# A change to a kernel

A Trainium2 kernel in raw Bass. Each change is traced through the code before it is run; then its result is given, and at the end why.

## The inputs

From the reference program:

~~~python
kernel_name = 'mk_conv_attn_hybrid_d4_conv_nhwc768_r4_3de461'
~~~

The reference program's inputs, by name, type and shape:

~~~text
x: float32 [4, 48, 48, 192]
L0_conv_rope_cos: float32 [2304, 12]
L0_conv_rope_sin: float32 [2304, 12]
L0_conv_Wq: float32 [96, 192]
L0_conv_Wk: float32 [96, 192]
L0_conv_Wv: float32 [96, 192]
L0_conv_q_bias: float32 [96]
L0_conv_v_bias: float32 [96]
L0_conv_Wp: float32 [192, 96]
L0_conv_bp: float32 [192]
L1_conv_w1: complex64 [4, 48, 48]
L1_conv_b1: complex64 [4, 48]
L1_conv_w2: complex64 [4, 48, 48]
L1_conv_b2: complex64 [4, 48]
L1_conv_Wb: float32 [192, 192]
L1_conv_bb: float32 [192]
L2_attn_Wq: float32 [192, 192]
L2_attn_bq: float32 [192]
L2_attn_Wk: float32 [192, 192]
L2_attn_bk: float32 [192]
L2_attn_Wv: float32 [192, 192]
L2_attn_bv: float32 [192]
L2_attn_Wc: float32 [192, 192]
L2_attn_bc: float32 [192]
L2_ffn_switch_w: float32 [192, 8]
L2_ffn_switch_b: float32 [8]
L2_ffn_w1: float32 [8, 192, 768]
L2_ffn_b1: float32 [8, 768]
L2_ffn_w2: float32 [8, 768, 192]
L2_ffn_b2: float32 [8, 192]
L3_attn_Wq: float32 [192, 192]
L3_attn_bq: float32 [192]
L3_attn_Wk: float32 [192, 192]
L3_attn_bk: float32 [192]
L3_attn_Wv: float32 [192, 192]
L3_attn_bv: float32 [192]
L3_ffn_weight: float32 [192, 192]
~~~

## The kernel

This version passes the check below. Parts that the changes do not touch are left out, as marked.

~~~python
import concourse.bass as bass
from concourse import mybir
from contextlib import ExitStack
F32, BF16, I32 = mybir.dt.float32, mybir.dt.bfloat16, mybir.dt.int32
ALU = mybir.AluOpType
ACT = mybir.ActivationFunctionType
X = mybir.AxisListType.X
P = 128
def allocators(nc, ctx, stage):
    ctx.enter_context(nc.cleanup_on_exit())
    def sb(name, shape, dtype):
        return ctx.enter_context(nc.sbuf_tensor(f"{stage}_{name}", shape, dtype))
    def ps(name, shape, dtype):
        return ctx.enter_context(nc.psum_tensor(f"{stage}_{name}", shape, dtype))
# ... lines 15 to 22 stand in the diff
        self.TILES = N // P
        self.CHUNKS = 6
        self.W = N // self.CHUNKS
        self.TPC = self.TILES // self.CHUNKS
        self.TURNS = 2 * self.CHUNKS
        HC = self.HC
        self.group_mean, self.identity = group_mean, identity
# ... lines 30 to 48 left out
    def each_image(self, eng, body):
        with eng.Fori(0, self.images // 2 - 1) as pair:
            for i in range(2):
                for c in range(self.CHUNKS):
                    body(pair * 2 + i, i, c, 2)
# ... lines 54 to 56 left out
    def load(self, sp, b, i, image, first=False):
# ... lines 58 to 60 left out
    def transposes(self, pe, b, i, c, first=False):
# ... lines 62 to 64 left out
        for half in range(2):
# ... lines 66 to 68 left out
            for k in range(self.TPC):
                last = nc.tensor.transpose(self.turned[half][0:HC, k * P:(k + 1) * P],
                                           self.x_in[i][:, c * self.TPC + k, half * HC:(half + 1) * HC],
                                           self.identity[:, :])
            last.then_inc(self.tr_full, 1)
    def copies(self, act, b, i, c, read=None, read_count=0):
        if read is not None and c == 0:
            act.wait_ge(read, read_count)
        for half in range(2):
            act.wait_ge(self.tr_full, b * self.TURNS + 2 * c + half + 1)
            self.nc.scalar.copy(self.xn[i][0:self.HC, half, c * self.W:(c + 1) * self.W],
# ... lines 80 to 125 left out
def rope_projections(nc, x, w_qkv, rotation, cos, sin, group_mean, ident, q_parts, k_parts, v_rows, heads, eps):
    images, N, C = x.shape
    HC = C // 2
    D = cos.shape[0]
    d = D // heads
    with ExitStack() as ctx:
        sb, ps, sem = allocators(nc, ctx, "rope")
        identity = sb("identity", [P, P], F32)
# ... lines 134 to 137 left out
        gn = GroupNorm(nc, sb, ps, sem, images, N, C, mean_matrix, identity)
        CH, W, TPC = gn.CHUNKS, gn.W, gn.TPC
# ... lines 140 to 155 left out
        def _(sp):
# ... lines 157 to 161 left out
            def body(b, i, c, following):
# ... lines 163 to 167 left out
                done = parts_out[c % 2]
                sp.dma_start(q_parts[b, 0:3, :, chunk].rearrange("s p n -> p s n"), parts[c % 2][:, 0, :, :]).then_inc(done, 16)
                sp.dma_start(q_parts[b, 3:5, :, chunk].rearrange("s p n -> p s n"), parts[c % 2][:, 0, 0:2, :]).then_inc(done, 16)
                sp.dma_start(k_parts[b, :, :, chunk].rearrange("s p n -> p s n"), parts[c % 2][:, 1, :, :]).then_inc(done, 16)
# ... lines 172 to 189 left out
        def _(pe):
            def body(b, i, c, following):
# ... lines 192 to 203 left out
                for t in range(TPC):
                    at = c * W + t * P
                    nc.tensor.matmul(v_bank[:, t, :], xn[:, 0, at:at + P], w[:, 0, 2, :], start=True, stop=False)
                    done = nc.tensor.matmul(v_bank[:, t, :], xn[0:HC, 1, at:at + P], w[0:HC, 1, 2, :],
                                            start=False, stop=True)
                done.then_inc(v_full, 1)
# ... lines 210 to 216 left out
                for r in range(2):
                    done = nc.tensor.matmul(rot_bank[0:D, r, 0:W], swap[:, :], linear[c % 2][:, r, :], start=True, stop=True)
                done.then_inc(rot_full, 1)
# ... lines 220 to 230 left out
        def _(act):
            def body(b, i, c, following):
                k = b * CH + c
                act.wait_ge(split_done, b * CH + max(c - 1, 0))
                for r in range(2):
                    act.wait_ge(qk_full, k * 2 + r + 1)
                    nc.scalar.copy(linear[c % 2][:, r, :], qk_bank[r][0:D, 0:W]).then_inc(qk_copied, 1)
# ... lines 238 to 254 left out
        def _(dve):
            def body(b, i, c, following):
# ... lines 257 to 265 left out
                nc.vector.tensor_tensor(turned_part[:, :, :], rot_bank[0:D, :, 0:W],
                                        sin_sb[:, chunk].unsqueeze(1).to_broadcast(both), ALU.mult).then_inc(rot_used, 1)
                nc.vector.tensor_tensor(value, value, cos_sb[:, chunk].unsqueeze(1).to_broadcast(both), ALU.mult)
# ... lines 269 to 291 left out
def split_terms(nc, dve, parts, value, rest):
    nc.vector.tensor_copy(parts[0], value)
    dve.drain()
    nc.vector.tensor_tensor(rest, value, parts[0], ALU.subtract)
    dve.drain()
    nc.vector.tensor_copy(parts[1], rest)
    dve.drain()
    return nc.vector.tensor_tensor(parts[2], rest, parts[1], ALU.subtract)
def softmax_heads(nc, q_parts, k_parts, q_runs, k_runs, v_rows, ident, m_rows, out_rows, N, d, scale):
    n_heads = v_rows.shape[0]
    heads = q_parts.shape[2] // d
    K = sum(n for _, n in q_runs) * d
    RUNS = len(q_runs)
    TILES = N // P
    THIRD = N // 3
    QC = THIRD // 2
    VC = THIRD // 4
    STEPS = 3 * TILES
    GROUP = 4
    PIECES = 3
    PT = TILES // PIECES
# ... lines 313 to 321 stand in the diff
        k_piece = [sb(f"k_piece{i}", [K + 3, PT * P], BF16) for i in range(PIECES)]
        v_piece = [sb(f"v_piece{i}", [P, PT, 32], F32) for i in range(PIECES)]
        q_next = [sb(f"q_next{i}", [K, N], BF16) for i in range(2)]
        k_next = [sb(f"k_next{i}", [K, N], BF16) for i in range(2)]
        probs = [sb(f"probs{i}", [P, THIRD], F32) for i in range(4)]
# ... lines 327 to 346 stand in the diff
        block = ctx.enter_context(nc.Block())
        def load_terms(eng, to, parts, runs, h, at, n, loaded):
            row = 0
            for slot, count in runs:
                eng.dma_start(to[row:row + count * d, 0:n],
                              parts[h // heads, slot:slot + count, bass.ds(h % heads * d, d), at:at + n])\
# ... lines 353 to 355 left out
        def _(sp):
            sp.dma_start(identity[:, :], ident).then_inc(ident_in, 16)
            def load_q(h, i):
                load_terms(sp, q_third[i], q_parts, q_runs, h, i * THIRD, THIRD, q_in[i])
            def load_kv(h, i):
                load_terms(sp, k_piece[i], k_parts, k_runs, h, i * PT * P, PT * P, kv_in[i])
                sp.dma_start(v_piece[i][:, :, :], v_rows[h, :, i * PT:(i + 1) * PT, :]).then_inc(kv_in[i], 16)
            def maxes_to_rows(h):
                sp.wait_ge(terms_ready, h + 1)
                sp.dma_start(m_rows[h, :, :].rearrange("t (j c) -> j t c", c=P), max_terms[:, :, :]).then_inc(maxes_out, 16)
            def load_maxes(h, i):
                sp.wait_ge(maxes_out, (h + 1) * 16)
                sp.dma_start(q_third[i][K:K + 3, :], m_rows[h, :, i * THIRD:(i + 1) * THIRD]).then_inc(maxes_in[i], 16)
# ... lines 369 to 374 left out
            with sp.Fori(0, n_heads - 1) as h:
                for i in range(2):
                    sp.wait_ge(scored, h * STEPS + (i + 1) * TILES)
                    load_q(h + 1, i)
                for i in range(PIECES - 1):
                    sp.wait_ge(valued, h * STEPS + 2 * TILES + (i + 1) * PT)
                    load_kv(h + 1, i)
                    if i == 0:
                        maxes_to_rows(h + 1)
                        for third in range(2):
                            load_maxes(h + 1, third)
                sp.wait_ge(scored, (h + 1) * STEPS)
                load_q(h + 1, 2)
                load_maxes(h + 1, 2)
                sp.wait_ge(valued, (h + 1) * STEPS)
                load_kv(h + 1, PIECES - 1)
        @block.gpsimd
        def _(pool):
            def load_next(h, i):
# ... lines 394 to 400 stand in the diff
                    if g == 0:
# ... lines 402 to 416 stand in the diff
                for i in range(2):
                    head(pair * 2 + i, i, 3)
            for following in range(3, -1, -1):
                head(n_heads - 1 - following, 1 - following % 2, following)
# ... lines 421 to 442 stand in the diff
                    pe.wait_ge(maxes_in[third], (h + 1) * 16)
                if third == 0 and t % PT == 0:
# ... lines 445 to 450 stand in the diff
                        last = nc.tensor.matmul(scores[n % 2][32 * g:32 * g + 32, c, 0:QC], k_piece[t // PT][:, at:at + 32],
                                                q_third[third][:, c * QC:(c + 1) * QC], start=True, stop=True)
                last.then_inc(scored, 1)
            def value(h, n):
# ... lines 455 to 463 stand in the diff
            def exponentials(h, i, following):
                done = 0
                def maxima(n):
                    nonlocal done
# ... lines 468 to 486 stand in the diff
                    maxima(2 * n + 1)
                if following:
                    score(h + 1, 0)
                value(h, STEPS - 2)
                value(h, STEPS - 1)
# ... lines 492 to 505 stand in the diff
        def _(dve):
# ... lines 507 to 530 stand in the diff
        def _(act):
# ... lines 532 to 539 stand in the diff
                    if n >= 4:
                        act.wait_ge(valued, h * STEPS + n - 3)
                    else:
# ... lines 543 to 557 stand in the diff
    CH = 6
    W = N // CH
    TPC = W // P
    S = expand.shape[1]
    SW = N // S
    SPC = S // CH
    with ExitStack() as ctx:
        sb, ps, sem = allocators(nc, ctx, "attn_out")
        w = sb("w_out", [D + 1, C], F32)
        copy_rows = sb("copy_rows", [heads * S, S, D], F32)
        rows = [sb(f"rows{i}", [D + 1, N], F32) for i in range(2)]
        totals, inverse = ([sb(f"{n}{i}", [heads * S, SW], F32) for i in range(2)] for n in ("totals", "inverse"))
        residual = [sb(f"residual{i}", [P, TPC, C], F32) for i in range(2)]
        result = [sb(f"result{i}", [P, TPC, C], F32) for i in range(2)]
# ... lines 572 to 581 left out
        def each_image(eng, body):
            with eng.Fori(0, images // 2 - 1) as pair:
                for i in range(2):
                    body(pair * 2 + i, i, True)
# ... lines 586 to 597 left out
        def _(pool):
            for i in range(2):
                nc.gpsimd.memset(rows[i][D:D + 1, :], 1.0).then_inc(ones_row, 1)
                pool.wait_ge(ones_row, i + 1)
            def load_rows(b, i):
                pool.dma_start(totals[i][:, :], head_rows[bass.ds(b * heads, heads), d, :].rearrange("h (s c) -> h s c", s=S)).then_inc(rows_in[i], 16)
                for h in range(heads):
                    pool.dma_start(rows[i][h * d:(h + 1) * d, :], head_rows[b * heads + h, 0:d, :]).then_inc(rows_in[i], 16)
# ... lines 606 to 636 left out
        def _(dve):
# ... lines 638 to 646 left out
            def image(b, i, following):
                for c in range(CH):
                    dve.wait_ge(spread, b * CH + c + 1)
                    part = rows[i][0:D, c * W:(c + 1) * W]
                    nc.vector.tensor_tensor(part, part, spread_bank[c % 2][0:D, 0:W], ALU.mult).then_inc(scaled, 1)
# ... lines 652 to 659 left out
        def _(act):
            with act.Fori(0, images) as b:
                for c in range(CH):
                    act.wait_ge(added, b * CH + c + 1)
                    act.dma_start(tokens(y, b, c), result[c % 2][:, :, :]).then_inc(stored[c % 2], 16)
            for i in range(2):
                act.wait_ge(stored[i], images * (CH // 2) * 16)
def fourier_front(nc, x, w_bias, group_mean, ident, row_dft, y, spectrum, eps):
    images, N, C = x.shape
    HC = C // 2
    TWO, OUT = row_dft.shape
    with ExitStack() as ctx:
        sb, ps, sem = allocators(nc, ctx, "fft_front")
        identity = sb("identity", [P, P], F32)
# ... lines 674 to 676 left out
        gn = GroupNorm(nc, sb, ps, sem, images, N, C, mean_matrix, identity)
        CH, W, TPC = gn.CHUNKS, gn.W, gn.TPC
# ... lines 679 to 682 left out
        result = [sb(f"result{i}", [P, TPC, C], F32) for i in range(2)]
# ... lines 684 to 716 left out
        def _(pe):
            def body(b, i, c, following):
# ... lines 719 to 722 left out
                for n in range(PAIRS):
                    for half in range(2):
                        at = c * W + n * TWO
                        done = nc.tensor.transpose(back_bank[0:TWO, n // 2, (n % 2 * 2 + half) * HC:(n % 2 * 2 + half + 1) * HC],
                                                   xn[0:HC, half, at:at + TWO], identity[0:HC, 0:HC])
                done.then_inc(back_full, 1)
# ... lines 729 to 731 left out
                for t in range(TPC):
                    at = c * W + t * P
                    nc.tensor.matmul(wide_bank[:, t, 0:C], xn[:, 0, at:at + P], w[:, 0, :], start=True, stop=False)
                    done = nc.tensor.matmul(wide_bank[:, t, 0:C], xn[0:HC, 1, at:at + P], w[0:HC, 1, :],
                                            start=False, stop=True)
                done.then_inc(biased, 1)
# ... lines 738 to 803 left out
def fourier_mix(nc, spectrum, column_dft, mix, mix_bias, column_inverse, ident, mixed):
# ... lines 805 to 810 left out
    with ExitStack() as ctx:
        sb, ps, sem = allocators(nc, ctx, "fft_mix")
        identity = sb("identity", [P, P], F32)
# ... lines 814 to 820 left out
        bank = [ps(f"bank{i}", [P, 512], F32) for i in range(4)]
# ... lines 822 to 840 left out
        def _(pe):
            pe.wait_ge(consts_in, 80)
            pe.wait_ge(negated, 1)
            with pe.Fori(0, images) as b:
# ... lines 845 to 881 left out
                for at, width in BACKS:
                    to = take()
                    pe.wait_ge(free, b * USES + 3 * GROUPS + min((at + width - 1) // (2 * C), len(TURNS) - 1) + 1)
# ... lines 885 to 888 left out
        def _(dve):
            dve.wait_ge(consts_in, 80)
            nc.vector.tensor_scalar(weights[:, :, 2, :, :], weights[:, :, 1, :, :], -1.0, None, ALU.mult).then_inc(negated, 1)
# ... lines 892 to 926 left out
def fourier_back(nc, mixed, row_inverse, x, y):
    images, N, C = x.shape
    OUT, TWO = row_inverse.shape
    TILES = N // TWO
    PAIRS = TILES // 2
    PER = 4
    DEEP = 3
    with ExitStack() as ctx:
        sb, ps, sem = allocators(nc, ctx, "fft_back")
        w = sb("row_inverse", [OUT, TWO], F32)
        rows = [sb(f"rows{i}", [OUT, PER, C], F32) for i in range(DEEP)]
        residual = [sb(f"residual{i}", [TWO, PER, C], F32) for i in range(DEEP)]
        result = [sb(f"result{i}", [TWO, PER, C], F32) for i in range(DEEP)]
        bank = [ps(f"bank{i}", [P, 2, 512], F32) for i in range(2)]
# ... lines 941 to 988 left out
    def __init__(self, nc, sb, ps, sem, N, C, identity, turned=None):
        self.nc, self.N, self.C, self.HC = nc, N, C, C // 2
        self.TILES = N // P
        self.CHUNKS = 6
        self.W = N // self.CHUNKS
        self.TPC = self.TILES // self.CHUNKS
        self.identity = identity
# ... lines 996 to 1007 left out
    def load(self, sp, b, image, first=False):
# ... lines 1009 to 1048 left out
def wide_attention(nc, x, w_qk, w_v, w_out, out_bias, ident, y, eps, scale):
    images, N, C = x.shape
    HC = C // 2
    TILES = N // P
    ROWS = N // C
    CHUNKS = [(c, min(512, N - c)) for c in range(0, N, 512)]
    TGROUPS = [(t, min(4, TILES - t)) for t in range(0, TILES, 4)]
    with ExitStack() as ctx:
        sb, ps, sem = allocators(nc, ctx, "wide")
        identity = sb("identity", [P, P], F32)
        wqk, wv = sb("wqk", [HC + 1, 2, 2, 2, P], F32), sb("wv", [HC + 1, 2, C], F32)
        wo, bo = sb("wo", [P, 4, C], F32), sb("bo", [HC, C], F32)
        ring = [ps(f"ring{i}", [P, 512], F32) for i in range(2)]
# ... lines 1062 to 1069 left out
        scores = ps("scores", [P, 5 * 512], F32)
# ... lines 1071 to 1084 left out
        OVER = C - P
# ... lines 1086 to 1119 left out
        def _(pe):
            def projections(b):
                for n in range(USES):
                    pe.wait_ge(proj_free, b * USES + max(n - 3, 0))
                    if n < QK_USES:
                        i, rest = divmod(n, 2 * ln.CHUNKS)
# ... lines 1126 to 1137 left out
            def long_part(i, c):
                at, width = CHUNKS[c]
                nc.tensor.matmul(scores[:, at:at + width], qk_t[:, 0, 0, i * P:(i + 1) * P], qk_t[:, 1, 0, at:at + width],
                                 start=True, stop=False)
            def short_parts(i):
                for c, (at, width) in enumerate(CHUNKS):
                    rows = slice(c % 2 * OVER, c % 2 * OVER + OVER)
# ... lines 1145 to 1147 left out
            def turn(b, i, g):
# ... lines 1149 to 1199 left out
        def _(act):
            with act.Fori(0, images) as b:
                ln.root(act, b)
                ln.copies(act, b, proj_full, b * USES)
                for n in range(USES):
# ... lines 1205 to 1207 left out
                    if n < QK_USES:
                        i, rest = divmod(n, 2 * ln.CHUNKS)
# ... lines 1210 to 1214 left out
                def exponentials(i):
                    act.wait_ge(shifted, b * TILES + i + 1)
                    act.wait_ge(pt_full, (b * TILES + max(i - 1, 0)) * NG)
                    act.wait_ge(scaled, b * TILES + max(i - 1, 0))
                    nc.scalar.activation(probs[i % 2][:, :], scores[:, 0:N], ACT.Exp, bias=shift[:, i % 2:i % 2 + 1],
                                         scale=scale, accum_out=total[:, i % 2:i % 2 + 1]).then_inc(exped, 1)
# ... lines 1221 to 1232 left out
        def _(dve):
# ... lines 1234 to 1251 left out
            def image(b, with_next):
# ... lines 1253 to 1264 left out
                for m in range(TILES // 3):
                    for f in range(2):
                        n = 2 * m + f
                        dve.wait_ge(out_full, b * OUTS + n + 1)
                        rows = residual[:, f, 2 * m:2 * m + 2, :].rearrange("p j c -> p (j c)")
# ... lines 1270 to 1278 left out
        self.nc, self.R, self.T, self.HC, self.identity = nc, rows, tiles, C // 2, identity
# ... lines 1280 to 1304 left out
    def normalise(self, dve, k, i, x, first=False):
# ... lines 1306 to 1315 left out
    def transposes(self, pe, k, i, first=False):
# ... lines 1317 to 1331 left out
def retention_projections(nc, x, rows, slots, top_probs, y, w_qk, w_v, ident, q_parts, k_parts, k_rows, v_rows, heads, eps):
# ... lines 1333 to 1336 left out
    TPC = N // P // CH
    W = TPC * P
    CHUNKS = images * CH
    VH = CH // 2
    with ExitStack() as ctx:
        sb, ps, sem = allocators(nc, ctx, "ret_proj")
        identity = sb("identity", [P, P], F32)
# ... lines 1344 to 1349 left out
        rest = sb("rest", [HC, 2, 2, W], F32)
# ... lines 1351 to 1511 left out
def route_tokens(nc, x, w_route, expert_code, token_row, earlier, ident, rows, slots, top_probs, capacity, eps):
    images, N, C = x.shape
    HC = C // 2
    E = w_route.shape[2]
    T = images * N // P
    CH = 6
    TPC = N // P // CH
    W = TPC * P
    CHUNKS = images * CH
    with ExitStack() as ctx:
        sb, ps, sem = allocators(nc, ctx, "route")
        identity = sb("identity", [P, P], F32)
# ... lines 1524 to 1526 left out
        before_f32, before, ones = sb("before_f32", [P, P], F32), sb("before", [P, P], BF16), sb("ones", [P, P], BF16)
        norm = TokenNorm(nc, sb, ps, sem, P, TPC, C, identity)
# ... lines 1529 to 1533 left out
        top, peak, total, prob, first = (sb(n, [P, T], F32) for n in ("top", "peak", "total", "prob", "first"))
        hot, value, mark = (sb(n, [P, E, T], F32) for n in ("hot", "value", "mark"))
        mark_bf = sb("mark_bf", [P, E, T], BF16)
        sums = [sb(f"sums{i}", [P, E, T], F32) for i in range(2)]
# ... lines 1538 to 1550 left out
        counted, count_summed, ones_set = sem("counted"), sem("count_summed"), sem("ones_set")
# ... lines 1552 to 1567 left out
        def _(sp):
# ... lines 1569 to 1581 left out
            def store(k, i):
                sp.dma_start(chunk_of(rows, k * W + E * capacity), norm.normal[i][:, :, :]).then_inc(own_rows[i], 16)
# ... lines 1584 to 1597 left out
        def _(pool):
            nc.gpsimd.memset(zeros[:, :], 0.0).then_inc(zeros_set, 1)
            pool.wait_ge(zeros_set, 1)
            nc.gpsimd.memset(ones[:, :], 1.0).then_inc(ones_set, 1)
            pool.wait_ge(ones_set, 1)
            norm.set_ones(pool)
            def keep(k, i):
                pool.wait_ge(norm.normed, k + 1)
                pool.nop()
                nc.gpsimd.tensor_copy(tokens[:, bass.ds(k * TPC, TPC), :], norm.normal[i][:, :, :]).then_inc(kept_copy, 1)
# ... lines 1608 to 1618 left out
        def _(pe):
# ... lines 1620 to 1629 left out
            pe.wait_ge(ones_set, 1)
# ... lines 1631 to 1664 left out
        def _(dve):
            def counts(compare, bits):
# ... lines 1667 to 1669 left out
                with nc.allow_low_precision("counts"):
                    nc.vector.reduce_sum(count_bf[:, :], mark[:, :, :], axis=X).then_inc(counted, 1)
            def places(n, marks):
# ... lines 1673 to 1677 left out
                now, width = 0, 1
                while width < T:
# ... lines 1680 to 1682 left out
                    now, width = 1 - now, 2 * width
# ... lines 1684 to 1759 left out
            nc.vector.tensor_tensor(rank[:, :, :], rank[:, :, :], mark[:, :, :], ALU.mult)
# ... lines 1761 to 1764 left out
            nc.vector.tensor_scalar(room[:, :], code[:, :], float(E), float(capacity), ALU.add, ALU.mult)
# ... lines 1766 to 1768 left out
            nc.vector.tensor_tensor(place[:, :, :], place[:, :, :], kept[:, :, :], ALU.mult)
            nc.vector.tensor_reduce(placed[:, :], kept[:, :, :].rearrange("p e t -> p t e"), axis=X, op=ALU.add)
            dve.drain()
            nc.vector.tensor_reduce(slot_f[:, :], place[:, :, :].rearrange("p e t -> p t e"), axis=X, op=ALU.add)
            nc.vector.tensor_scalar(placed[:, :], placed[:, :], -1.0, 1.0, ALU.mult, ALU.add)
            dve.drain()
            nc.vector.tensor_tensor(placed[:, :], placed[:, :], own_row[:, :], ALU.mult)
# ... lines 1776 to 1779 left out
def run_experts(nc, rows, w_in, b_in, w_out, b_out, ident, capacity):
    E, HC, _, F = w_in.shape
    C = 2 * HC
    OVER = C - P
    FT = F // P
    TP = 120
    TILES = capacity // TP
    CHUNKS = 3
    TPC = TILES // CHUNKS
    W = TPC * TP
    with ExitStack() as ctx:
        sb, ps, sem = allocators(nc, ctx, "experts")
        identity = sb("identity", [P, P], F32)
# ... lines 1793 to 1804 left out
        ident_in = sem("ident_in")
        tokens_in, weights_in, stored = ([sem(f"{n}{i}") for i in range(2)] for n in ("tokens_in", "weights_in", "stored"))
        tr_full, tr_copied, hid_full, hid_done, out_full, out_done = (
            sem(n) for n in ("tr_full", "tr_copied", "hid_full", "hid_done", "out_full", "out_done"))
        block = ctx.enter_context(nc.Block())
        NT, NH, NO = 2 * CHUNKS, FT * CHUNKS, 2 * CHUNKS
        WEIGHT_DMAS = 9
# ... lines 1812 to 1818 stand in the diff
                body(E - 2 + i, i, i == 0)
        def chunk_after(e, i, c):
            return (e, i, c + 1) if c + 1 < CHUNKS else (e + 1, 1 - i, 0)
        def bank_of(i, c, f):
            return hid_bank[((i * CHUNKS + c) * FT + f) % 4]
        @block.sync
        def _(sp):
# ... lines 1826 to 1829 left out
                for to, of in [(w1[i][0:HC, :, 0, :], low[:, :, 0, :]), (w1[i][HC:P, :, 0, :], high[0:P - HC, :, 0, :]),
                               (w1[i][0:P - HC, :, 1, :], low[OVER:HC, :, 1, :]), (w1[i][P - HC:P, :, 1, :], high[:, :, 1, :]),
                               (w1_over[i][OVER:P, :, :], high[HC - OVER:HC, :, 0, :]), (w1_over[i][0:OVER, :, :], low[0:OVER, :, 1, :]),
                               (b1[i][:, :], b_in[e, :, :]), (w2[i][:, :, :], w_out[e, :, :, :]),
                               (b2[i][:, :], b_out[e, :].partition_broadcast(TP))]:
                    sp.dma_start(to, of).then_inc(weights_in[i], 16)
            sp.dma_start(identity[:, :], ident).then_inc(ident_in, 16)
# ... lines 1837 to 1843 stand in the diff
                    load_tokens(e + 2, i)
                    sp.wait_ge(out_done, (e + 1) * NO)
# ... lines 1846 to 1852 stand in the diff
                    pool.dma_start(expert_rows(pair * 2 + i), results[i][:, :, :]).then_inc(stored[i], 16)
            for i in range(2):
                pool.wait_ge(stored[i], E // 2 * 16)
        @block.tensor
        def _(pe):
            def turn(e, i, g, first=False):
                c, part = divmod(g, 2)
# ... lines 1860 to 1863 left out
                for t in range(TPC):
                    last = nc.tensor.transpose(tr_bank[part][:, t * TP:(t + 1) * TP],
                                               tokens[i][:, c * TPC + t, part * OVER:part * OVER + P], identity[0:TP, 0:TP])
# ... lines 1867 to 1893 left out
            def body(e, i, following):
                for c in range(CHUNKS):
# ... lines 1896 to 1899 left out
                    if following:
                        turn(e + 1, 1 - i, 2 * c)
# ... lines 1902 to 1904 left out
                    if following:
                        turn(e + 1, 1 - i, 2 * c + 1)
            pe.wait_ge(ident_in, 16)
            for g in range(NT):
                turn(0, 0, g, first=True)
# ... lines 1910 to 1953 left out
def retention_heads(nc, q_parts, k_parts, q_runs, k_runs, v_rows, decay, out_rows, N, d):
    n_heads = v_rows.shape[0]
    heads = q_parts.shape[2] // d
    K = sum(n for _, n in q_runs) * d
    RUNS = len(q_runs)
    TILES = N // P
    HALF = N // 2
    QC = HALF // 3
    VC = HALF // 4
    STEPS = 2 * TILES
    PIECES = 3
    PT = TILES // PIECES
    with ExitStack() as ctx:
        sb, ps, sem = allocators(nc, ctx, "retention")
        table = sb("decay_table", [P, 2 * N - P], F32)
        q_half = [sb(f"q_half{i}", [K, HALF], BF16) for i in range(2)]
        k_piece = [sb(f"k_piece{i}", [K, PT * P], BF16) for i in range(PIECES)]
        v_piece = [sb(f"v_piece{i}", [P, PT, 32], F32) for i in range(PIECES)]
        weights = [sb(f"decayed{i}", [P, HALF], F32) for i in range(4)]
        third = [sb(f"third{i}", [P, QC], F32) for i in range(3)]
        scores = [ps(f"scores{i}", [P, 3, 512], F32) for i in range(2)]
        sums = [ps(f"sums{i}", [P, 512], F32) for i in range(2)]
        result = [sb(f"result{i}", [P, VC], F32) for i in range(2)]
        table_in = sem("table_in")
        q_in = [sem(f"q_in{i}") for i in range(2)]
        kv_in = [sem(f"kv_in{i}") for i in range(PIECES)]
        scored, decayed, valued = sem("scored"), sem("decayed"), sem("valued")
        third_copied, third_decayed = sem("third_copied"), sem("third_decayed")
        copied, stored = sem("copied"), [sem(f"stored{i}") for i in range(2)]
# ... lines 1983 to 1994 left out
        def _(sp):
# ... lines 1996 to 1998 left out
            def load_kv(h, i):
                load_terms(sp, k_piece[i], k_parts, k_runs, h, i * PT * P, PT * P, kv_in[i])
                sp.dma_start(v_piece[i][:, :, :], v_rows[h, :, i * PT:(i + 1) * PT, :]).then_inc(kv_in[i], 16)
            def store(h, half):
                sp.wait_ge(copied, h * 2 + half + 1)
                for g in range(4):
                    at = half * HALF + g * VC
                    sp.dma_start(out_rows[h, :, at:at + VC], result[half][32 * g:32 * g + d, :]).then_inc(stored[half], 16)
# ... lines 2007 to 2010 left out
            with sp.Fori(0, n_heads - 1) as h:
                sp.wait_ge(scored, h * STEPS + TILES)
                load_q(h + 1, 0)
                store(h, 0)
                for i in range(PIECES):
                    sp.wait_ge(valued, h * STEPS + TILES + (i + 1) * PT)
# ... lines 2017 to 2021 left out
            for half in range(2):
                sp.wait_ge(stored[half], n_heads * 64)
        @block.tensor
        def _(pe):
            def score(h, n, first):
                half, t = divmod(n, TILES)
                if n % TILES == 0:
                    pe.wait_ge(q_in[half], (h + 1) * 16 * RUNS)
                if half == 0 and t % PT == 0:
                    pe.wait_ge(kv_in[t // PT], (h + 1) * 16 * (RUNS + 1))
                if not first or n >= 2:
                    pe.wait_ge(decayed, h * STEPS + n - 1)
                    pe.wait_ge(third_copied, h * STEPS + n - 1)
                for c in range(3):
                    for g in range(4):
                        at = t % PT * P + 32 * g
                        last = nc.tensor.matmul(scores[n % 2][32 * g:32 * g + 32, c, 0:QC], k_piece[t // PT][:, at:at + 32],
                                                q_half[half][:, c * QC:(c + 1) * QC], start=True, stop=True)
                last.then_inc(scored, 1)
            def value(h, n, first=False):
                half, t = divmod(n, TILES)
                pe.wait_ge(decayed, h * STEPS + n + 1)
                pe.wait_ge(third_decayed, h * STEPS + n + 1)
                if t == 0 and not first:
                    pe.wait_ge(copied, h * 2 + half - 1)
# ... lines 2047 to 2064 left out
        def _(dve):
            def head(h, first=False):
                for n in range(STEPS):
                    dve.wait_ge(scored, h * STEPS + n + 1)
                    if not first or n >= 4:
                        dve.wait_ge(valued, h * STEPS + n - 3)
                    nc.vector.tensor_tensor(weights[n % 4][:, 0:2 * QC].rearrange("p (c q) -> p c q", c=2),
                                            scores[n % 2][:, 0:2, 0:QC],
                                            table[:, table_at(n):table_at(n) + 2 * QC].rearrange("p (c q) -> p c q", c=2),
                                            ALU.mult).then_inc(decayed, 1)
# ... lines 2075 to 2079 left out
        def _(pool):
            def head(h, first=False):
                for n in range(STEPS):
                    pool.wait_ge(third_copied, h * STEPS + n + 1)
                    if not first or n >= 4:
                        pool.wait_ge(valued, h * STEPS + n - 3)
# ... lines 2086 to 2093 left out
        def _(act):
            def copy_sums(h, half):
                act.wait_ge(valued, h * STEPS + (half + 1) * TILES)
                act.wait_ge(stored[half], h * 64)
                nc.scalar.copy(result[half][:, :], sums[half][:, 0:VC]).then_inc(copied, 1)
            def head(h, first=False):
                for n in range(STEPS):
                    act.wait_ge(scored, h * STEPS + n + 1)
                    if not first or n >= 3:
                        act.wait_ge(third_decayed, h * STEPS + n - 2)
                    nc.scalar.copy(third[n % 3][:, :], scores[n % 2][:, 2, 0:QC]).then_inc(third_copied, 1)
# ... lines 2105 to 2112 left out
def retention_output(nc, x, head_rows, k_rows, group_mean, w_t, ident, y, heads, eps):
# ... lines 2114 to 2121 left out
    TPC = HH // 2
# ... lines 2123 to 2125 left out
    with ExitStack() as ctx:
        sb, ps, sem = allocators(nc, ctx, "ret_out")
        identity = sb("identity", [P, P], F32)
        mean_matrix = sb("mean_matrix", [HC, HC], F32)
        raw, signs = sb("raw", [HC, 2, C], F32), sb("signs", [HC, 2, C], F32)
        rows = [sb(f"rows{i}", [HC, N], F32) for i in range(2)]
# ... lines 2132 to 2137 left out
        norm = TokenNorm(nc, sb, ps, sem, U, TPC, C, identity)
        bank = [ps(f"bank{i}", [P, 512], F32) for i in range(2)]
# ... lines 2140 to 2163 left out
        def _(sp):
            def load_rows(b, rh):
                image_rows = head_rows[bass.ds(b * heads, heads), :, :].rearrange("h r n -> (h r) n")
                sp.dma_start(rows[rh][:, :], image_rows[rh * HC:(rh + 1) * HC, :]).then_inc(rows_in[rh], 16)
# ... lines 2168 to 2195 left out
        def _(pool):
            def add_keys(b, rh):
                pool.wait_ge(rows_in[rh], (b + 1) * 32)
                nc.gpsimd.tensor_tensor(rows[rh][:, :], rows[rh][:, :], keys[rh][:, :], ALU.add).then_inc(keyed, 1)
# ... lines 2200 to 2206 left out
        def _(pe):
            def group(rhs, count):
# ... lines 2209 to 2344 left out
def dit_blocks(nc, x, first, fourier, wide, experts, retention, sign_w, tables, out):
# ... lines 2346 to 2351 left out
    D = heads * d
# ... lines 2353 to 2368 left out
    E = experts["w_in"].shape[0]
    T = images * N // P
    capacity = int(1.25 * images * N / E)
    rows = scratch("expert_rows", (E * capacity + images * N, C))
# ... lines 2373 to 2419 left out
def kernel(**inputs):
# ... lines 2421 to 2427 left out
    E = given["L2_ffn_w1"].shape[0]
# ... lines 2429 to 2450 left out
    first = {"w_qkv": np.stack([by_halves(g("Wq").T, g("q_bias")), by_halves(g("Wk").T), by_halves(g("Wv").T, g("v_bias"))], 2),
             "cos": np.tile(g("rope_cos").T, (8, 1)), "sin": np.tile(g("rope_sin").T, (8, 1)),
             "w_out": np.concatenate([g("Wp").T, g("bp")[None]])}
# ... lines 2454 to 2489 left out
    result = run_bass_kernel_spmd(nc, [arrays], core_ids=[0])
    return result.results[0]["out"].reshape(B, H, W, C)
~~~

## The check

Each version is built for the chip and then run in the instruction-level simulator with its race detector on. The run must end, and the outputs must be finite and agree with the reference within bounds. A version can fail by a data race, a semaphore race, a deadlock, NaN or inf, wrong values, a read of memory that it has not written, or a refusal by the build. The simulator fills memory that was never written with NaN and refuses most reads of bytes that still belong to an earlier tile.

## Change 1, to the kernel above

~~~diff
--- before.py
+++ after.py
@@ -15,8 +15,6 @@
     def sem(name):
         return nc.alloc_semaphore(f"{stage}_{name}")
     return sb, ps, sem
-def hinted(nc, eng, start, end):
-    return nc.Fori(start, end, engines=bass.OrderedEngineSet([eng.engine]), hint_back_edge=True)
 class GroupNorm:
     def __init__(self, nc, sb, ps, sem, images, N, C, group_mean, identity):
         self.nc, self.images, self.N, self.HC = nc, images, N, C // 2
@@ -313,9 +311,11 @@
     CHUNKS = [(c, min(512, N - c)) for c in range(0, N, 512)]
     NC = len(CHUNKS)
     MAXES = TILES * NC
-    AHEAD = 23
-    TURN = STEPS - 14
-    RING = MAXES + 1
+    AHEAD = MAXES // 3
+    TURN = STEPS - STEPS // 3
+    TOP_STEP = TURN + 3
+    DEEP = 3
+    LONG = 10
     with ExitStack() as ctx:
         sb, ps, sem = allocators(nc, ctx, "softmax")
         q_third = [sb(f"q_third{i}", [K + 3, THIRD], BF16) for i in range(3)]
@@ -327,20 +327,22 @@
         identity = sb("identity", [P, P], F32)
         part_max = sb("part_max", [P, TILES, NC], F32)
         row_max = sb("row_max", [P, TILES], F32)
-        neg_max = sb("neg_max", [TILES, P], F32)
+        tops, one = sb("tops", [TILES, P], F32), sb("one", [TILES, P], F32)
         rest = sb("rest", [TILES, P], F32)
         max_terms = sb("max_terms", [TILES, 3, P], BF16)
         result = [sb(f"result{i}", [P, VC], F32) for i in range(2)]
         scores = [ps(f"scores{i}", [P, 2, 512], F32) for i in range(2)]
-        sums = [ps(f"sums{i}", [P, 512], F32) for i in range(2)]
-        ring = [ps(f"ring{i}", [P, 512], F32) for i in range(2)]
+        sums = ps("sums", [P, 512], F32)
+        ring = [ps(f"ring{i}", [P, 512], F32) for i in range(DEEP)]
+        turned_top = scores[TOP_STEP % 2][0:TILES, 1, QC:QC + P]
         ident_in = sem("ident_in")
         q_in = [sem(f"q_in{i}") for i in range(3)]
         kv_in = [sem(f"kv_in{i}") for i in range(PIECES)]
         next_in = [sem(f"next_in{i}") for i in range(2)]
         scored, exped, valued = sem("scored"), sem("exped"), sem("valued")
         ring_full, ring_free = sem("ring_full"), sem("ring_free")
-        row_ready, terms_ready = sem("row_ready"), sem("terms_ready")
+        row_ready, top_turned, top_copied = sem("row_ready"), sem("top_turned"), sem("top_copied")
+        term_made, terms_ready = sem("term_made"), sem("terms_ready")
         maxes_out = sem("maxes_out")
         maxes_in = [sem(f"maxes_in{i}") for i in range(3)]
         copied, stored, ones_set = sem("copied"), sem("stored"), sem("ones_set")
@@ -394,7 +396,9 @@
                 load_terms(pool, q_next[i], q_parts, q_runs, h, 0, N, next_in[i])
                 load_terms(pool, k_next[i], k_parts, k_runs, h, 0, N, next_in[i])
             for i in range(PIECES):
-                pool.memset(k_piece[i][K:K + 3, :], 1.0).then_inc(ones_set, 1)
+                pool.memset(k_piece[i][K:K + 3, :], -1.0).then_inc(ones_set, 1)
+            pool.memset(one[:, :], 1.0).then_inc(ones_set, 1)
+            pool.wait_ge(ones_set, PIECES + 1)
             def store_sums(h, third):
                 for g in range(4):
                     at = third * THIRD + g * VC
@@ -402,15 +406,29 @@
                         pool.wait_ge(copied, h * 3 + third + 1)
                     pool.dma_start(out_rows[h, :, at:at + VC], result[third % 2][32 * g:32 * g + d + 1, :])\
                         .then_inc(stored, 16)
+            def top_terms(h):
+                pool.wait_ge(top_copied, h + 1)
+                pool.wait_ge(maxes_out, h * 16)
+                nc.gpsimd.tensor_tensor(max_terms[:, 0, :], tops[:, :], one[:, :], ALU.mult).then_inc(term_made, 1)
+                pool.wait_ge(term_made, h * 3 + 1)
+                nc.gpsimd.tensor_tensor(rest[:, :], tops[:, :], max_terms[:, 0, :], ALU.subtract).then_inc(term_made, 1)
+                pool.wait_ge(term_made, h * 3 + 2)
+                nc.gpsimd.tensor_tensor(max_terms[:, 1, :], rest[:, :], one[:, :], ALU.mult).then_inc(term_made, 1)
+                pool.wait_ge(term_made, h * 3 + 3)
+                nc.gpsimd.tensor_tensor(max_terms[:, 2, :], rest[:, :], max_terms[:, 1, :], ALU.subtract)\
+                  .then_inc(terms_ready, 1)
             def head(h, i, following):
                 store_sums(h, 0)
                 store_sums(h, 1)
+                if following:
+                    top_terms(h + 1)
                 if following > 2:
-                    pool.wait_ge(ring_full, (h + 1) * RING + MAXES)
+                    pool.wait_ge(ring_full, (h + 2) * MAXES)
                     load_next(h + 3, 1 - i)
                 store_sums(h, 2)
             for i in range(2):
                 load_next(i, i)
+            top_terms(0)
             pool.wait_ge(ring_full, MAXES)
             load_next(2, 0)
             with pool.Fori(0, n_heads // 2 - 2) as pair:
@@ -421,22 +439,22 @@
             pool.wait_ge(stored, n_heads * 192)
         @block.tensor
         def _(pe):
-            def max_chunk(h, i, m):
+            def max_chunk(h, i, m, first=False):
                 j, c = divmod(m, NC)
                 at, width = CHUNKS[c]
                 if m == 0:
                     pe.wait_ge(next_in[i], (h - i + 2) * 16 * RUNS)
-                pe.wait_ge(ring_free, h * RING + max(m - 1, 0))
+                if not first or m >= DEEP:
+                    pe.wait_ge(ring_free, h * MAXES + m - DEEP + 1)
                 for g in range(4):
                     rows = j * P + 32 * g
-                    last = nc.tensor.matmul(ring[m % 2][32 * g:32 * g + 32, 0:width], q_next[i][:, rows:rows + 32],
+                    last = nc.tensor.matmul(ring[m % DEEP][32 * g:32 * g + 32, 0:width], q_next[i][:, rows:rows + 32],
                                             k_next[i][:, at:at + width], start=True, stop=True)
                 last.then_inc(ring_full, 1)
-            def max_transpose(h):
-                pe.wait_ge(ring_free, h * RING + MAXES - 1)
+            def turn_top(h):
                 pe.wait_ge(row_ready, h + 1)
-                nc.tensor.transpose(ring[MAXES % 2][0:TILES, 0:P], row_max[:, :], identity[:, :]).then_inc(ring_full, 1)
-            def score(h, n, first=False):
+                nc.tensor.transpose(turned_top, row_max[:, :], identity[:, :]).then_inc(top_turned, 1)
+            def score(h, n, first=False, last_head=False):
                 third, t = divmod(n, TILES)
                 if t == 0:
                     pe.wait_ge(q_in[third], (h + 1) * 16 * RUNS)
@@ -445,6 +463,8 @@
                     pe.wait_ge(kv_in[t // PT], (h + 1) * 16 * (RUNS + 1))
                 if n or not first:
                     pe.wait_ge(exped, h * STEPS + n - 1)
+                if n == TOP_STEP + 2 and not last_head:
+                    pe.wait_ge(top_copied, h + 2)
                 for c in range(2):
                     for g in range(4):
                         at = t % PT * P + 32 * g
@@ -455,9 +475,9 @@
                 third, t = divmod(n, TILES)
                 pe.wait_ge(exped, h * STEPS + n + 1)
                 if t == 0:
-                    pe.wait_ge(copied, h * 3 + max(third - 1, 0))
+                    pe.wait_ge(copied, h * 3 + third)
                 for g in range(4):
-                    last = nc.tensor.matmul(sums[third % 2][32 * g:32 * g + 32, 0:VC], v_piece[t // PT][:, t % PT, :],
+                    last = nc.tensor.matmul(sums[32 * g:32 * g + 32, 0:VC], v_piece[t // PT][:, t % PT, :],
                                             probs[n % 4][:, g * VC:(g + 1) * VC],
                                             start=(t == 0), stop=(t == TILES - 1))
                 last.then_inc(valued, 1)
@@ -468,19 +488,17 @@
                     turn, steps = 2 * TURN, 2 * STEPS
                     share = AHEAD + (MAXES - AHEAD) * (n + 1) // turn if n < turn else MAXES + AHEAD * (n + 1 - turn) // (steps - turn)
                     while following and done < min(share, MAXES if following == 1 else MAXES + AHEAD):
-                        if done == MAXES:
-                            max_transpose(h + 1)
                         if done < MAXES:
                             max_chunk(h + 1, 1 - i, done)
                         else:
                             max_chunk(h + 2, i, done - MAXES)
                         done += 1
-                    if following == 1 and done == MAXES and n == turn:
-                        max_transpose(h + 1)
                 done = AHEAD
                 for n in range(STEPS):
                     if n:
-                        score(h, n)
+                        score(h, n, last_head=not following)
+                    if n == TOP_STEP and following:
+                        turn_top(h + 1)
                     maxima(2 * n)
                     if n >= 2:
                         value(h, n - 2)
@@ -492,14 +510,14 @@
             pe.wait_ge(ident_in, 16)
             pe.wait_ge(ones_set, PIECES)
             for m in range(MAXES):
-                max_chunk(0, 0, m)
-            max_transpose(0)
+                max_chunk(0, 0, m, first=True)
+            turn_top(0)
             for m in range(AHEAD):
                 max_chunk(1, 1, m)
             score(0, 0, first=True)
-            with pe.Fori(0, n_heads // 2 - 1) as pair:
-                for i in range(2):
-                    exponentials(pair * 2 + i, i, 2)
+            with pe.Fori(0, (n_heads - 2) // LONG) as run:
+                for i in range(LONG):
+                    exponentials(run * LONG + i, i % 2, 2)
             exponentials(n_heads - 2, 0, 1)
             exponentials(n_heads - 1, 1, 0)
         @block.vector
@@ -507,24 +525,13 @@
             def maxima(h):
                 for m in range(MAXES):
                     j, c = divmod(m, NC)
-                    dve.wait_ge(ring_full, h * RING + m + 1)
-                    nc.vector.reduce_max(part_max[:, j, c:c + 1], ring[m % 2][:, 0:CHUNKS[c][1]], axis=X)\
+                    dve.wait_ge(ring_full, h * MAXES + m + 1)
+                    nc.vector.reduce_max(part_max[:, j, c:c + 1], ring[m % DEEP][:, 0:CHUNKS[c][1]], axis=X)\
                       .then_inc(ring_free, 1)
-                dve.wait_ge(ring_free, h * RING + MAXES)
+                dve.wait_ge(ring_free, (h + 1) * MAXES)
+                dve.wait_ge(top_turned, h)
                 nc.vector.reduce_max(row_max[:, :], part_max[:, :, :], axis=X).then_inc(row_ready, 1)
-                dve.wait_ge(ring_full, h * RING + RING)
-                dve.wait_ge(maxes_out, h * 16)
-                nc.vector.tensor_scalar(neg_max[:, :], ring[MAXES % 2][0:TILES, 0:P], -1.0, None, ALU.mult)\
-                  .then_inc(ring_free, 1)
-                dve.drain()
-                nc.vector.tensor_copy(max_terms[:, 0, :], neg_max[:, :])
-                dve.drain()
-                nc.vector.tensor_tensor(rest[:, :], neg_max[:, :], max_terms[:, 0, :], ALU.subtract)
-                dve.drain()
-                nc.vector.tensor_copy(max_terms[:, 1, :], rest[:, :])
-                dve.drain()
-                nc.vector.tensor_tensor(max_terms[:, 2, :], rest[:, :], max_terms[:, 1, :], ALU.subtract)\
-                  .then_inc(terms_ready, 1)
+                dve.wait_ge(row_ready, h + 1)
             with dve.Fori(0, n_heads) as h:
                 maxima(h)
         @block.scalar
@@ -532,8 +539,12 @@
             def copy_sums(h, third):
                 act.wait_ge(valued, h * STEPS + (third + 1) * TILES)
                 act.wait_ge(stored, h * 192 + (128 if third == 2 else 0))
-                nc.scalar.copy(result[third % 2][:, :], sums[third % 2][:, 0:VC]).then_inc(copied, 1)
-            def exponentials(h, first, last):
+                nc.scalar.copy(result[third % 2][:, :], sums[:, 0:VC]).then_inc(copied, 1)
+            def copy_top(h):
+                act.wait_ge(top_turned, h + 1)
+                act.wait_ge(terms_ready, h)
+                nc.scalar.copy(tops[:, :], turned_top).then_inc(top_copied, 1)
+            def exponentials(h, first, last, last_head=False):
                 for n in range(STEPS):
                     third, t = divmod(n, TILES)
                     act.wait_ge(scored, h * STEPS + n + 1)
@@ -543,15 +554,20 @@
                         act.wait_ge(valued, h * STEPS)
                     nc.scalar.activation(probs[n % 4][:, :].rearrange("p (c q) -> p c q", c=2),
                                          scores[n % 2][:, :, 0:QC], ACT.Exp, scale=scale).then_inc(exped, 1)
+                    if n == TOP_STEP and not last_head:
+                        copy_top(h + 1)
                     if t == 1 and third:
                         copy_sums(h, third - 1)
                     elif t == 1 and not first:
                         copy_sums(h - 1, 2)
                 if last:
                     copy_sums(h, 2)
-            with act.Fori(0, n_heads // GROUP) as group:
+            copy_top(0)
+            with act.Fori(0, n_heads // GROUP - 1) as group:
                 for i in range(GROUP):
                     exponentials(group * GROUP + i, i == 0, i == GROUP - 1)
+            for i in range(GROUP):
+                exponentials(n_heads - GROUP + i, i == 0, i == GROUP - 1, i == GROUP - 1)
 def attention_output(nc, x, head_rows, w_out, expand, y, heads, d):
     images, N, C = x.shape
     D = heads * d
@@ -1812,7 +1828,7 @@
         def expert_rows(e):
             return rows[bass.ds(e * capacity, capacity), :].rearrange("(t p) c -> p t c", p=TP)
         def each_expert(eng, body):
-            with hinted(nc, eng, 0, E // 2 - 1) as pair:
+            with eng.Fori(0, E // 2 - 1) as pair:
                 for i in range(2):
                     body(pair * 2 + i, i, True)
             for i in range(2):
@@ -1837,7 +1853,7 @@
             for i in range(2):
                 load_tokens(i, i)
                 load_weights(i, i)
-            with hinted(nc, sp, 0, E // 2 - 1) as pair:
+            with sp.Fori(0, E // 2 - 1) as pair:
                 for i in range(2):
                     e = pair * 2 + i
                     sp.wait_ge(tr_full, (e + 1) * NT)
@@ -1846,7 +1862,7 @@
                     load_weights(e + 2, i)
         @block.gpsimd
         def _(pool):
-            with hinted(nc, pool, 0, E // 2) as pair:
+            with pool.Fori(0, E // 2) as pair:
                 for i in range(2):
                     pool.wait_ge(out_done, (pair * 2 + i + 1) * NO)
                     pool.nop()
~~~

### Trace

1. Hunks in order.
- `hinted` is removed; three expert loops become plain `Fori` with the same bounds.
- Constants: `AHEAD = MAXES // 3`, `TURN`, `TOP_STEP`, `DEEP = 3`, `LONG = 10`; `RING` goes.
- Buffers: `tops`, `one`; one `sums` bank; three `ring` banks; `turned_top` inside a `scores` tile.
- Semaphores: `top_turned`, `top_copied`, `term_made`.
- Pool: the memset becomes -1.0; `one` is set; `top_terms` is added; the `ring_full` count changes.
- PE: `max_chunk` uses `m % DEEP`; `turn_top` replaces `max_transpose`; `score` gains a wait; `value` uses `sums`; the loop runs `LONG` heads.
- DVE: the term split leaves; waits on `top_turned`, `row_ready` come.
- ACT: `copy_top`; the last group is peeled.

2. Sizes. `scores = ps("scores", [P, 5 * 512])` and `CH = 6` fit N = 2304. Then TILES 18, THIRD 768, QC 384, VC 192, STEPS 54, NC 5, MAXES 90, AHEAD 30, TURN 36, TOP_STEP 39. PSUM: `scores` 4 banks, `sums` 1, `ring` 3, total 8. `turned_top` is `scores[1][0:18, 1, 384:512]`, fp32, inside one bank and beside the score columns 0:384.

3. Head count. PE runs `(n_heads - 2) // 10 * 10 + 2` heads, which equals n_heads only if 10 divides n_heads - 2. `np.tile(..., (8, 1))` gives 8 heads per image. The input list gives `x` as [4, 48, 48, 192]: 4 images give 32 heads and 3 runs. `capacity = int(1.25 * images * N / E)` with `TP = 120` and three chunks fits 4 images and 8 experts (1440). 10 divides 30, so this point closes.

4. Ring slots. Is slot `m % 3` continuous across heads? 90 is a multiple of 3, so global chunk G = 90h + m uses slot G % 3. PE waits `ring_free >= G - 2`, so reduce G - 3 is complete. Head 1, m = 0: count 88, reduce 87, slot 0. With `first=True` the negative counts for m < 3 are skipped. `ring_full` now has 90 increments per head, matching DVE's `h * MAXES + m + 1`. Pool's `(h + 2) * MAXES` means head h + 1's chunks have completed before `load_next(h + 3, 1 - i)` overwrites their buffer.

5. PE schedule. With turn = 72, `share` is 30 + 60(n+1)//72, reaching 90 at n = 71 (step 35). It reaches 120 at n = 107. So all of head h + 1's chunks are issued before `turn_top(h + 1)` at step 39 waits on `row_ready >= h + 2`. DVE's `top_turned >= h + 1` was given in the previous head. Chunks of head h + 2 start at n = 73 and wait for ring reduces only, so no cycle forms here.

6. Bank of `turned_top`, steady state. At n = 39 PE issues `score(h, 39)` into `scores[1]`, then `turn_top(h + 1)` into `scores[1][0:18, 1, 384:512]`. `score` ends with `last.then_inc(scored, 1)`. ACT waits `scored >= h * 54 + 40` and runs the Exp reading `scores[1][:, :, 0:QC]`, which includes bank c = 1 on all quadrants. The transpose waits only on `row_ready`. Does any line order it against that Exp? The Exp waits on `scored` and `valued >= h * 54 + 36`. That count is `value(h, 35)`, issued at step 37, before the transpose. The transpose waits on no `exped` count: the last such waits on PE are `exped >= 38` in `score` and `>= 37` in `value(h, 36)`. `top_turned` is awaited only in `copy_top`, after the Exp. Nothing orders them.

7. Timing of that pair. The semaphore fires when the last score matmul completes, and the transpose follows it on PE. If `row_ready` is already met and ACT is still busy with Exp 38, the transpose finishes first. If ACT is idle, or `row_ready` arrives late, the transpose writes quadrant 0 of that bank while the Exp reads it. The Trainium skill, page "PSUM — Partial Sum Buffer", states that two engines on one bank and quadrant collide even at disjoint columns, and that guarding is by bank and quadrant, not address. The bytes are disjoint, so a byte-level test finds nothing; the check counts bank conflicts as races. This access pair occurs once per head.

8. Prologue of the same bank. `turn_top(0)` is followed by `score(0, 0, first=True)` into `scores[0]`, then `score(0, 1)`, which waits `exped >= 0` and writes `scores[1]` bank 1. ACT's `copy_top(0)` reads that bank after `top_turned >= 1`. `score(0, 1)` does wait on nothing from `top_copied`, but `score(0, 0)` waits `maxes_in[third] >= 16`, which follows `terms_ready`, which follows `top_copied >= 1`. The chain orders it. In steady state `score(h, 41)` waits `top_copied >= h + 2`, and the next transpose comes later still.

9. `top_terms`. `tops` is written by `copy_top` after `terms_ready >= h`, so Pool's previous reads are done. `max_terms` is overwritten after `maxes_out >= h * 16`. Each read after write has a `term_made` wait, three per head. The next head's write of `rest` follows `top_copied`, which follows `terms_ready`. All operands are SBUF, as GpSimd requires; the Trainium skill does not say whether mixed fp32 and bf16 operands are refused there. The sign is right: +max terms times rows of -1.0 equal the old product.

10. `ones_set`. PE waits for 3 while Pool now increments four times, the fourth for `one`. Page "GPSIMD Engine Reference" of the Trainium skill says consecutive Pool instructions are no barrier between cores, but a core starts the next instruction only as it finishes its share, and an instruction completes when all eight cores are done, so completion order follows issue order. A count of 3 means the three `k_piece` rows, and `one` cannot stand in place of one of them. The later chain through Pool's `ones_set >= 4`, `top_terms(0)` and `maxes_in` covers the data. The wait is ambiguous only if same-engine increments count as unordered, a lesser risk.

11. Single `sums`. `value` at t = 0 waits `copied >= 3h + third`, the copy of the previous third. For n = 18, PE issues it at step 20 after `score(h, 20)`; ACT runs `copy_sums(h, 0)` after Exp 19, needing `valued >= 18` from step 19. For third 0 the copy of (h - 1, 2) comes at n = 1 or at group end. Third 2's copy needs `stored`, and Pool issues `store_sums(h, 0)` before `top_terms`. At step 38, `copy_sums(h, 1)` precedes `copy_top` at 39, matching Pool's order. No deadlock.

12. `row_max`. DVE overwrites it after `top_turned >= h`; `row_ready >= h + 1` guards `part_max` for the next head. SP's `maxes_to_rows(h + 1)` follows `valued >= 42` of head h and needs only steps up to 39. The peeled ACT group skips `copy_top` for the last head alone, matching PE's `following = 0`.

13. Weighing. Counts, signs and slots close. The unordered pair of step 6, PE transpose against ACT's Exp in bank 1 of `scores[1]`, first arises in head 0 at step 39 and has no ordering on any schedule. The `ones_set` ambiguity is a possible fault only. The forecast is a PSUM bank conflict; a pass remains likely enough if only overlapping bytes or real overlap in time are flagged.

Verdict before the run: it fails with a data race (chance of passing: 42 in 100).

### Result

The version failed with a data race.

~~~text
PsumBankConflict: PSUM bank conflict (core 0): Activation READ(softmax_scores1) and the earlier PE WRITE(softmax_scores1) both use PSUM bank 3, partitions 0-31, and nothing orders them: the earlier instruction is PE instruction #1650 and engine Activation is only synchronized with PE instructions through #1649.
Prior Instruction I-4027 :  PE Matmult wait:S[softmax_row_ready]>=R[PE_tmp_3943] out=[dt.float32@softmax_scores1_set+896:[[1024, 18], [1, 128]]] in=[dt.float32@softmax_identity_set:[[128, 128], [1, 128]], dt.float32@softmax_row_max_set:[[18, 128], [1, 18]]] start_tensor_calc=True stop_tensor_calc=True is_transpose=True tile_size=(128, 32) tile_position=(0, 0)  update:S[softmax_top_turned]++1
Current Instruction I-20650 : ACT Activation wait:S[softmax_valued]>=R[Activation_tmp_20623] out=[dt.float32@softmax_probs3_set:[[768, 128], [1, 768]]] in=[dt.float32@softmax_scores1_set:[[1024, 128], [512, 2], [1, 384]], 0, 0.28867513459481287, 0] func=ActivationFunctionType.Exp  update:S[softmax_exped]++1
~~~

## Trying a fix

Step 6 found this. The message's PE Matmult I-4027, PE instruction #1650, is the `turn_top` transpose; I-20650 is the step 39 Exp, synchronized with PE only through #1649. Transposing before `score(h, 39)`, after step 37's Exp, puts it under the `scored` count.

~~~diff
--- before.py
+++ after.py
@@ -496,8 +496,9 @@
                 done = AHEAD
                 for n in range(STEPS):
+                    if n == TOP_STEP and following:
+                        pe.wait_ge(exped, h * STEPS + n - 1)
+                        turn_top(h + 1)
                     if n:
                         score(h, n, last_head=not following)
-                    if n == TOP_STEP and following:
-                        turn_top(h + 1)
                     maxima(2 * n)
                     if n >= 2:
~~~

The `exped` wait finishes step 37's Exp before the transpose, and the later `scored` increment covers the transpose for step 39's Exp. Head h + 1's chunks are issued by step 35, so `row_ready` closes no cycle. The score matmuls clear the bank's written-bits but leave the transposed data in columns 384:512. The `ones_set` wait could still hide a fault, but it was not reported before this conflict. Chance of passing: 86 in 100.

The patched version passed the check.

The pass confirms that the wait on `exped` and the transpose issued before `score(h, 39)` close the conflict, with the head count and `ones_set` left alone; the patched version was not run on a chip. It cures the fault. It gives up issuing the step 39 scores before `row_ready` arrives. Keeping `turn_top` after `score`, behind a wait for `exped` at `h * STEPS + n + 1`, would also order the pair by the printed waits (not run).

## Why change 1 failed

The deciding rule comes from the Trainium skill, page "PSUM — Partial Sum Buffer": two engines on one bank and quadrant must be ordered, whatever columns they touch. Before the change the maxima were transposed into a `ring` bank, guarded by `ring_free` and `ring_full`. By that page a chip would be harmed whenever the two accesses overlap in time, with `PSUM_COLLISION` and wrong reads (not run).

The trace in hindsight. Step 6 decided it, but is false in saying that `top_turned` is awaited only in `copy_top`: DVE's `maxima` waits on it too, which orders nothing before the Exp. Step 5 is false in saying that the chunks of head h + 2 wait for ring reduces only: the one with m = 0 also waits on `next_in`, whose loads Pool issues in its previous head, so no cycle forms. Step 11 is false in "At step 38, `copy_sums(h, 1)`": `t == 1` of third 2 is n = 37, and the order before `copy_top` still holds. Step 7's "once per head" overcounts: the last head skips `turn_top`. Step 2 guessed N = 2304; the 18, 384, 768 and 896 in the message confirm it. Step 8 rested on the left-out SP prologue, and the patched version passes with no wait added there. The patched version keeps the `LONG` loop, which agrees with step 3's head count, and keeps the `ones_set` wait, so the checker accepts step 10's case; its behaviour on a chip is not run.

To carry over. When a change places a new PE output in spare columns of a PSUM bank that ScalarE or VectorE reads or writes, check that semaphores order the new write against each of their accesses to that bank and quadrant, including the read released by the increment just before it.
